# A change to a kernel

A Trainium2 kernel in raw Bass. Each change is traced through the code before it is run; then its result is given, and at the end why.

## The inputs

The reference program's inputs, by name, type and shape:

~~~text
x: float32 [4, 1024, 256]
ctx_1024: float32 [4, 77, 256]
L0_xattn_W: float32 [256, 256]
L0_xattn_b: float32 [256]
L0_ffn_w_router: float32 [256, 8]
L0_ffn_w1: float32 [8, 256, 1024]
L0_ffn_b1: float32 [8, 1024]
L0_ffn_w2: float32 [8, 1024, 256]
L0_ffn_b2: float32 [8, 256]
L1_xattn_Wk: float32 [256, 256]
L1_xattn_Wv: float32 [256, 256]
L1_xattn_bv: float32 [256]
L1_xattn_Wq: float32 [256, 256]
L1_xattn_bq: float32 [256]
L1_xattn_Wo: float32 [256, 256]
L1_xattn_bo: float32 [256]
L1_ffn_w_gate: float32 [1024, 256]
L1_ffn_w_up: float32 [1024, 256]
L1_ffn_w_down: float32 [256, 1024]
~~~

## The kernel

This version passes the check below. Parts that the changes do not touch are left out, as marked.

~~~python
from contextlib import ExitStack
import concourse.bass as bass
from concourse import mybir
ALU = mybir.AluOpType
ACT = mybir.ActivationFunctionType
AX = mybir.AxisListType
F32 = mybir.dt.float32
F16 = mybir.dt.float16
# ... lines 9 to 14 stand in the diff
E, TOP, H = 8, 2, 1024
KD, KH = D // P, H // P
TOK = B * S
ST, TJ = 2, 4
TILES = TOK // P
# ... lines 20 to 25 stand in the diff
STAGES = 4
MAGIC = 1.5 * 2.0 ** 23
class Order:
    def __init__(self, eng, sem):
        self.eng, self.sem, self.n = eng, sem, 0
    def did(self, instruction):
        self.n += 1
        instruction.then_inc(self.sem, 1)
    def sync(self):
        if self.n:
            self.eng.wait_ge(self.sem, self.n)
    def clear(self):
        self.sync()
        self.eng.sem_clear(self.sem)
        self.n = 0
# ... lines 41 to 49 stand in the diff
            return stack.enter_context(nc.sbuf_tensor(name, shape, dt))
        def sem(name):
            return keep.enter_context(nc.semaphore(name))
        def pair(name):
            return [sem(f"{name}{s}") for s in range(ST)]
        def pair_sb(name, shape, dt, stack):
            return [sb(f"{name}{s}", shape, dt, stack) for s in range(ST)]
        ps = keep.enter_context(nc.psum_tensor("ps", [P, 8, 512], F32))
        ident = sb("ident", [P, P], F32)
        ident16 = sb("ident16", [P, P], F16)
        identb = sb("identb", [P, P], BF16)
        ones = sb("ones", [P, P], F32)
        onesb = sb("onesb", [P, P], BF16)
        before = sb("before", [P, P], BF16)
        iota8 = sb("iota8", [P, E], F32)
        magic = sb("magic", [P, 1], F32)
        wr_sb = sb("wr_sb", [P, KD, E], F32)
        ctx_sb = sb("ctx_sb", [M, B, D], F32)
        g0 = sb("g0", [P, KD, B * M], F32)
        c0 = sb("c0", [1, B * M], F32)
        g1 = sb("g1", [P, KD, B * M], F32)
# ... lines 71 to 86 stand in the diff
        s12 = ExitStack()
        w1h = sb("w1h", [P, E * KD, H], F16, s12)
        w1l = sb("w1l", [P, E * KD, H], F16, s12)
        w2h = sb("w2h", [P, E * KH, D], F16, s12)
# ... lines 91 to 113 left out
        s1 = ExitStack()
        xa = pair_sb("xa", [P, TJ, D], F32, s1)
        xn = pair_sb("xn", [P, TJ, D], F32, s1)
# ... lines 117 to 123 stand in the diff
        nt = pair_sb("nt", [P, 5, TJ], F32, s1)
        nmax = pair_sb("nmax", [P, TJ], F32, s1)
        esum = pair_sb("esum", [P, TJ], F32, s1)
        rinv = pair_sb("rinv", [P, TJ], F32, s1)
        pe_ = pair_sb("pe_", [P, TJ, E], F32, s1)
        top = pair_sb("top", [P, TJ, E], F32, s1)
        topi = pair_sb("topi", [P, TJ, E], U32, s1)
        ex2 = pair_sb("ex2", [P, TJ * TOP], F32, s1)
        hot = pair_sb("hot", [P, TJ * TOP, E], F32, s1)
        picks = pair_sb("picks", [P, TJ, E], BF16, s1)
        pri = pair_sb("pri", [P, TJ, E], BF16, s1)
# ... lines 135 to 159 stand in the diff
        by = sb("by", [P, 2, D], F32, s2)
        b2_sb = sb("b2_sb", [P, E, D], F32, s2)
# ... lines 162 to 170 stand in the diff
        wdT = sb("wdT", [P, KH, D], BF16, s3)
        xc = pair_sb("xc", [P, TJ, D], F32, s3)
        xn3 = pair_sb("xn3", [P, TJ, D], F32, s3)
        xT3 = pair_sb("xT3", [P, KD, TJ * P], F32, s3)
# ... lines 175 to 195 left out
        consts_made, pool_order, vec_order = sem("consts_made"), sem("pool_order"), sem("vec_order")
        ctx_in_sem, weights_in = sem("ctx_loaded"), sem("weights_loaded")
        setup_mm, setup_out, act_order = sem("setup_mm"), sem("setup_out"), sem("act_order")
        stage_full, high_done, low_done = (
            [sem(f"{name}{n}") for n in range(STAGES)] for name in ("stage_full", "high_done", "low_done"))
        x_in, ln1, xT1_mm, xT1, score_mm, score_max, probs = (
            pair(n) for n in ("x_in", "ln1", "xT1_mm", "xT1", "score_mm", "score_max", "probs"))
        probsT_mm, probsT, attn_mm, x1_made, x1_out, ln2 = (
            pair(n) for n in ("probsT_mm", "probsT", "attn_mm", "x1_made", "x1_out", "ln2"))
        xT2_mm, xT2, logit_mm, logit_max, gates, picked, rank_mm, placed, rows_sent = (
            pair(n) for n in ("xT2_mm", "xT2", "logit_mm", "logit_max", "gates", "picked", "rank_mm",
# ... lines 207 to 224 stand in the diff
                              "xq_made", "xqT_mm", "xqT_made"))
        gate_mm, up_mm, relu_made, relu2_made, h_made, h_scale, h_round, hq_made, down_mm = (
            sem(n) for n in ("gate_mm", "up_mm", "relu_made", "relu2_made", "h_made", "h_scale", "h_round", "hq_made",
                             "down_mm"))
        hqT_made = pair("hqT_made")
        xo_made, out_done, hq_seen = sem("xo_made"), pair("out_done"), sem("hq_seen")
# ... lines 231 to 245 left out
        def phase1(unit, loop, start=None):
            if start:
                start()
            with loop(0, B - 1) as b:
                unit((b, 0), (b, 1), (b + 1, 0))
# ... lines 251 to 256 stand in the diff
            def nth(u, b=0):
                return (b + u // ST, u % ST) if not isinstance(b, int) or 0 <= b * ST + u < B * ST else None
# ... lines 259 to 270 left out
        def block_rows(rows_ap, row):
            return rows_ap[bass.ds(row, BLK), :].rearrange("(h p) c -> p h c", p=P)
# ... lines 273 to 281 left out
        block = keep.enter_context(nc.Block())
        def pads(eng, experts):
            eng.wait_ge(zeros_made, 1)
            eng.wait_ge(pads_placed, 1)
            for e in experts:
                row = eng.value_load(pad_row[0:1, e:e + 1], min_val=0, max_val=E * REGION - BLK)
                eng.dma_start(block_rows(sent, row), zrow[:]).then_inc(pads_sent, 16)
        @block.sync
        def _(sp):
            for s in range(ST):
                sp.sem_inc(x1_out[s], 16)
            for n in range(STAGES):
                sp.sem_inc(low_done[n], 1)
            sp.dma_start(ctx_sb[:], ctx_in.rearrange("b m d -> m b d")).then_inc(ctx_in_sem, 16)
            for dst, src in ((w0_sb, w0), (wk_sb, wk), (wq_sb, wq), (wv_sb, wv), (wo_sb, wo), (wr_sb, wr)):
                sp.dma_start(dst[:], src.rearrange("(k p) d -> p k d", p=P)).then_inc(weights_in, 16)
# ... lines 298 to 308 left out
            def load_x(b, s):
                sp.wait_ge(x1_out[s], 16 * b + 16)
                sp.dma_start(xa[s][:], token_rows(x_rows, b, s)).then_inc(x_in[s], 16)
            def load_piece(b, n):
                e_off, which, half = stage_piece(n)
# ... lines 314 to 318 left out
                sp.dma_start(staged(n, which), src).then_inc(stage_full[n % STAGES], 16)
            def sp_unit(routing, attention, first):
# ... lines 321 to 324 left out
                sp.dma_start(token_rows(x1_rows, b, s), xa[s][:]).then_inc(x1_out[s], 16)
# ... lines 326 to 336 left out
            phase1(sp_unit, sp.Fori, sp_start)
            for s in range(ST):
# ... lines 339 to 365 stand in the diff
                sp.wait_ge(xo_made, tile_no(b, s, TJ - 1) + 1)
                sp.dma_start(token_rows(out_rows, b, s), xo[s][:]).then_inc(out_done[s], 16)
            def x1_of(b, s):
                sp.dma_start(xe[s][:], token_rows(x1_rows, b, s)).then_inc(x1_in[s], 16)
# ... lines 370 to 372 left out
            def turned_hidden(t, j):
                sp.wait_ge(hq_made, t + 1)
                sp.sem_inc(hq_seen, 1)
                sp.dma_start_transpose(out=hqT[j % 2][:], in_=hq[j % 2][:]).then_inc(hqT_made[j % 2], 16)
            def sp_unit(b, s, before_, second, first, prep):
                for j in range(TJ):
                    turned_hidden(tile_no(b, s, j), j)
                    if j == 0 and prep:
                        sp.wait_ge(x3_made[prep[1]], prep[0])
# ... lines 382 to 386 left out
            for s in range(ST):
                sp.wait_ge(out_done[s], 16 * B + 16)
        @block.gpsimd
        def _(pool):
# ... lines 391 to 400 left out
            g.affine_select(out=ident[:], in_=ident[:], compare_op=ALU.not_equal, fill=1.0,
                            base=0, pattern=[[-1, P]], channel_multiplier=1)
            o.did(g.affine_select(out=before[:], in_=before[:], compare_op=ALU.is_gt, fill=0.0,
                                  base=0, pattern=[[1, P]], channel_multiplier=-1))
            o.sync()
# ... lines 406 to 415 stand in the diff
            pool.wait_ge(tern_saved, 16 * 3)
            def low_half(b, n):
                e_off, which, half = stage_piece(n)
                at = weight_at(which, half, b * 2 + e_off)
                hi, lo = ((w1h, w1l), (w2h, w2l))[which]
# ... lines 421 to 423 left out
            def send(s, ns):
                for n in ns:
                    g.indirect_dma_start(sent, bass.IndirectOffsetOnAxis(x_slot[s][:, n:n + 1], 0),
# ... lines 427 to 432 stand in the diff
                pool.reg_add(turn[s], turn[s], 1)
                send(s, range(0, TJ * TOP // 2))
                low_half(b, 4 * s + 2)
                low_half(b, 4 * s + 3)
                send(s, range(TJ * TOP // 2, TJ * TOP))
                pool.wait_ge(rows_sent[s], 16 * TJ * TOP * b + 16 * TJ * TOP)
# ... lines 439 to 451 stand in the diff
                o.did(instruction)
                o.sync()
            def newton(b, s, guess, key, done):
                awaited(guess, 1, f"{key}{s}", b, b + 1)
                y, minus_half, t, off = (nt3[s][:, n, :] for n in (1, 2, 3, 4))
                for _ in range(3):
                    step(g.tensor_tensor(t, y, y, ALU.mult))
                    step(g.tensor_tensor(t, t, minus_half, ALU.mult))
                    step(g.tensor_scalar(t, t, 1.5, None, ALU.add))
# ... lines 461 to 516 stand in the diff
        def _(act):
            a = nc.scalar
            BM = B * M
            def out_of(n, dst, src):
                act.wait_ge(setup_mm, n)
                a.activation(dst, src, ACT.Copy).then_inc(setup_out, 1)
# ... lines 523 to 544 left out
            a.activation(c0[:], ps[0:1, 6, 0:BM], ACT.Copy).then_inc(setup_out, 1)
            act.wait_ge(setup_mm, 11)
            a.activation(g1[:], ps[:, 2:4, 0:BM], ACT.Copy, scale=scale)
            a.activation(c1[:], ps[0:1, 7, 0:BM], ACT.Copy, scale=scale).then_inc(setup_out, 1)
            for h in range(2):
                out_of(12 + h, vo[:, 2 * h:2 * h + 2, :], ps[0:M, 4 + h, :].rearrange("p (b n) -> p b n", b=2))
            def high_half(b, n):
                e_off, which, half = stage_piece(n)
                at = weight_at(which, half, b * 2 + e_off)
                act.wait_ge(stage_full[n % STAGES], 16 * (b * (8 // STAGES) + n // STAGES) + 16)
                a.activation((w1h, w2h)[which][:, at, :], staged(n, which), ACT.Copy).then_inc(high_done[n % STAGES], 1)
# ... lines 556 to 604 left out
            def act_start1():
                norm1(0, 0)
                xT1_out(0, 0)
                exps1(0, 0)
                probsT_out(0, 0)
# ... lines 610 to 616 stand in the diff
            with act.Fori(0, NBLK) as n:
                e = act.value_load(block_expert[0:1, bass.ds(n, 1)], min_val=0, max_val=E - 1)
                for c in range(KH):
                    act.wait_ge(hid_mm, KH * n + c + 1)
                    bias = bcols[:, bass.ds(e * KH + (3 * KD + c), 1)]
                    act.wait_ge(tables, 1)
# ... lines 623 to 627 left out
            def xT3_out(b, s):
                act.wait_ge(xT3_mm[s], b + 1)
                a.activation(xT3[s][:], attn_ps, ACT.Copy).then_inc(xT3_made[s], 1)
            def exps3(b, s):
                act.wait_ge(score3_max[s], b + 1)
# ... lines 633 to 681 left out
            phase3(act_unit, act.Fori, act_start)
        @block.vector
        def _(dve):
# ... lines 685 to 691 stand in the diff
                for j in range(TJ):
                    last = v.bn_stats(stat_[:, j, :], src[:, j, :])
                o.did(last)
# ... lines 695 to 714 left out
                v.scalar_tensor_tensor(off, mv_[:, :, 0], -1.0, y, ALU.mult, ALU.mult).then_inc(done, 1)
            def neg_max(dst, src, done):
                v.tensor_reduce(dst[:], src, AX.X, ALU.max, negate=True).then_inc(done, 1)
            def step(instruction):
                o.did(instruction)
                o.sync()
# ... lines 721 to 724 left out
            dve.wait_ge(consts_made, 1)
# ... lines 726 to 732 left out
            def x1(b, s):
# ... lines 734 to 743 left out
                dve.wait_ge(x1_made[s], b + 1)
                row_factors(xa[s], stat[s], mv[s], nt[s], ln2_rstd[s])
# ... lines 746 to 754 stand in the diff
            def picked_experts(b, s):
                dve.wait_ge(gates[s], b + 1)
                o.did(v.reciprocal(rinv[s][:], esum[s][:]))
# ... lines 758 to 763 left out
                o.did(last)
                o.sync()
                for j in range(TJ):
# ... lines 767 to 788 stand in the diff
                ranks = bank_c(s)[:, 64:64 + TJ * E].rearrange("p (j e) -> p j e", j=TJ)
                o.did(v.tensor_tensor(prod[s][:].rearrange("p (j k) e -> p j k e", k=TOP),
                                      hot[s][:].rearrange("p (j k) e -> p j k e", k=TOP),
                                      ranks.unsqueeze(2).to_broadcast([P, TJ, TOP, E]), ALU.mult))
# ... lines 793 to 800 stand in the diff
                second_norm(*routing)
                sent_rows(*routing)
# ... lines 803 to 812 left out
            def ternary_weights():
# ... lines 814 to 816 left out
                for n in range(3):
# ... lines 818 to 820 left out
                    v.tensor_scalar(ternq[n], w, MAGIC, None, ALU.subtract).then_inc(tern_quant, 1)
                    dve.wait_ge(tern_quant, n + 1)
            def dve_start1():
# ... lines 824 to 828 left out
                o.clear()
            phase1(dve_unit1, dve.Fori, dve_start1)
            dve.wait_ge(consts_made, 2)
# ... lines 832 to 873 stand in the diff
                    o.did(v.tensor_copy(hidh[:, c:c + 2, :], hid[:, c:c + 2, :]))
# ... lines 875 to 888 stand in the diff
                    src = ps[:, 5 + k, :].bitcast(BF16)
                    if n < 2:
                        last = v.tensor_copy((wgT, wuT)[n][:, k, :], src)
                    else:
# ... lines 893 to 909 stand in the diff
                step(last)
                for j in range(TJ):
# ... lines 912 to 914 left out
                step(v.tensor_scalar(ve, mv3[s][:, :, 1], LN_EPS, None, ALU.add))
                v.tensor_scalar(minus_half, ve, -0.5, None, ALU.mult)
                step(v.tensor_scalar(t.bitcast(I32), ve.bitcast(I32), 1, None, ALU.logical_shift_right))
# ... lines 918 to 924 stand in the diff
                neg_max(nmax3[s], by_tile(attn_ps[:, 0, :], M), score3_max[s])
            def x3(b, s):
                dve.wait_ge(probs3[s], b + 1)
# ... lines 928 to 948 left out
            def row_integers(b, s):
                o.sync()
                v.tensor_scalar(xq[s][:], xn3[s][:], MAGIC, None, ALU.subtract).then_inc(xq_made[s], 1)
# ... lines 952 to 955 left out
            def x4(b, s, j):
                dve.wait_ge(down_mm, tile_no(b, s, j) + 1)
                v.scalar_tensor_tensor(xo[s][:, j, :], down_ps, hm[s][:, 4, j:j + 1], xc[s][:, j, :],
                                       ALU.mult, ALU.add).then_inc(xo_made, 1)
            def dve_unit(b, s, before_, second, first, prep):
                for j in range(TJ):
# ... lines 962 to 966 left out
                    v.tensor_tensor(hh[j % 2][:], relu[j % 2][:], up_ps, ALU.mult).then_inc(h_made, 1)
# ... lines 968 to 974 left out
                    v.tensor_scalar(fac, inv, 127.0, hfac[s][:, 0, j:j + 1], ALU.mult, ALU.mult).then_inc(h_scale, 1)
# ... lines 976 to 982 left out
                    v.tensor_scalar(hq[j % 2][:], hr[j % 2][:], MAGIC, None, ALU.subtract).then_inc(hq_made, 1)
# ... lines 984 to 990 left out
                        x3(*second)
                        ln4_stats(*second)
# ... lines 993 to 1000 stand in the diff
                x3(0, 0)
                dve.wait_ge(x3_made[0], 1)
                row_factors(xc[0], stat3[0], mv3[0], nt3[0], ln4_rstd[0])
                dve.sem_inc(ln3_guess[0], 1)
                dve.sem_inc(ln4_guess[0], 1)
# ... lines 1006 to 1011 left out
        def _(pe):
            BM = B * M
            for s in range(ST):
                pe.sem_inc(placed[s], 1)
            pe.sem_inc(by_made, 1)
            def mm(out_, lhsT, rhs, first, last):
                return nc.tensor.matmul(out_, lhsT, rhs, start=first, stop=last)
            def tr(out_, in_, identity):
                return nc.tensor.matmul(out_, in_, identity, start=True, stop=True, is_transpose=True)
            pe.wait_ge(consts_made, 1)
# ... lines 1022 to 1027 left out
            tr(ps[:, 6, 0:NROW], bcols_in[:], ident[0:NROW, 0:NROW]).then_inc(setup_mm, 1)
# ... lines 1029 to 1050 left out
            for b in range(B):
                dst = ps[0:M, 4 + b // 2, b % 2 * D:b % 2 * D + D]
# ... lines 1053 to 1059 left out
            mm(ps[:, 7, 0:3], ones[:], tsum[:], True, True).then_inc(tern_total, 1)
# ... lines 1061 to 1066 left out
            def scores(bank, b, xT_, g_, c_):
                at = bass.ds(b * M, M)
                for j in range(TJ):
                    dst = bank[:, j * P:j * P + M]
# ... lines 1071 to 1083 left out
            def turn1(b, s):
                pe.wait_ge(ln1[s], b + 1)
                transposed_tiles(s, xn[s], ident[:], bank_wide(s)).then_inc(xT1_mm[s], 1)
# ... lines 1087 to 1096 left out
            def turn2(b, s):
                pe.wait_ge(ln2[s], b + 1)
                transposed_tiles(s, xn[s], ident[:], bank_wide(s)).then_inc(xT2_mm[s], 1)
# ... lines 1100 to 1106 left out
            def ranks(b, s):
                pe.wait_ge(picked[s], b + 1)
                dst = bank_c(s)[:, 64:64 + TJ * E]
                mm(dst, before[:], picks[s][:].rearrange("p j e -> p (j e)"), True, False)
                mm(dst, onesb[:], pri[s][:].rearrange("p j e -> p (j e)"), False, True).then_inc(rank_mm[s], 1)
# ... lines 1112 to 1125 left out
                turn_probs1(0, 0)
                attend1(0, 0)
# ... lines 1128 to 1148 stand in the diff
                    dst = ps[:, c % 4, 0:BLK]
                    cols = slice(c * P, (c + 1) * P)
# ... lines 1151 to 1161 stand in the diff
                    rows_ = slice(h * P, (h + 1) * P)
                    for c in range(KH):
                        if h == 0 and c % 2 == 0:
                            pe.wait_ge(hid_split, KH // 2 * n + c // 2 + 1)
                        hi = w2h[:, bass.ds(e * KH + c, 1), :].rearrange("p a n -> p (a n)")
                        lo = w2l[:, bass.ds(e * KH + c, 1), :].rearrange("p a n -> p (a n)")
                        mm(dst, hidh[:, c, rows_], hi, c == 0, False)
# ... lines 1169 to 1176 stand in the diff
                    pe.wait_ge(tern_out, n)
                for k in range(KD):
                    for c in range(KH):
                        at = c * D + k * P if n < 2 else k * H + c * P
# ... lines 1181 to 1183 left out
            def turn3(b, s):
                pe.wait_ge(ln3[s], b + 1)
                transposed_tiles(s, xn3[s], ident[:], attn_ps).then_inc(xT3_mm[s], 1)
            def scores3(b, s):
                pe.wait_ge(xT3_made[s], b + 1)
                scores(attn_ps[:, 0, :], b, xT3[s], g1, c1).then_inc(score3_mm[s], 1)
            def turn_probs3(b, s):
                pe.wait_ge(probs3[s], b + 1)
# ... lines 1192 to 1199 left out
            def down(b, s, t, j):
                pe.wait_ge(hqT_made[j % 2], b * (16 * ST * TJ // 2) + (16 * (s * TJ // 2 + j // 2) + 16))
# ... lines 1202 to 1281 left out
~~~

## The check

Each version is built for the chip and then run in the instruction-level simulator with its race detector on. The run must end, and the outputs must be finite and agree with the reference within bounds. A version can fail by a data race, a semaphore race, a deadlock, NaN or inf, wrong values, a read of memory that it has not written, or a refusal by the build. The simulator fills memory that was never written with NaN and refuses most reads of bytes that still belong to an earlier tile.

## Change 1, to the kernel above

~~~diff
--- before.py
+++ after.py
@@ -9,6 +9,7 @@
 BF16 = mybir.dt.bfloat16
 I32 = mybir.dt.int32
 U32 = mybir.dt.uint32
+U16 = mybir.dt.uint16
 P = 128
 B, S, D = 4, 1024, 256
 M = 77
@@ -20,6 +21,10 @@
 BLK = 256
 NBLK = TOK * TOP // BLK + E - 1
 REGION = TOK + BLK
+VOID = E * REGION
+ROW = 2 * D + 2 * E + 2
+UNITS = B * 2
+CELLS = UNITS * E
 NROW = 3 * KD + E * KH
 LN_EPS = 1e-5
 Q_EPS = 1e-5
@@ -41,9 +46,8 @@
 def build(nc, x, ctx_in, w0, b0, wr, w1, b1, w2, b2, wk, wv, bv, wq, bq, wo, bo, wg, wu, wd, out):
     x_rows = x.rearrange("b s d -> (b s) d")
     out_rows = out.rearrange("b s d -> (b s) d")
-    x1_rows = nc.dram_tensor("x1_rows", (TOK, D), F32, kind="Internal").ap()
-    sent = nc.dram_tensor("sent", (E * REGION, 2 * D), F16, kind="Internal").ap()
-    made = nc.dram_tensor("made", (NBLK * BLK, D), F32, kind="Internal").ap()
+    x1_rows = nc.dram_tensor("x1_rows", (TOK + BLK, D), F32, kind="Internal").ap()
+    sent = nc.dram_tensor("sent", (VOID + BLK, ROW), U16, kind="Internal").ap()
     tern_kept = nc.dram_tensor("tern_kept", (3, P, H // P * D), BF16, kind="Internal").ap()
     with ExitStack() as keep:
         def sb(name, shape, dt, stack=keep):
@@ -71,16 +75,15 @@
         c1 = sb("c1", [1, B * M], F32)
         vo = sb("vo", [M, B, D], F32)
         bcols = sb("bcols", [P, NROW], F32)
-        expert = sb("expert", [P, TILES * TOP], F32)
-        weight = sb("weight", [P, TILES * TOP], F32)
-        rank = sb("rank", [P, TILES * TOP], F32)
-        y_slot = sb("y_slot", [P, TILES * TOP], U32)
+        snap = sb("snap", [P, UNITS, E], BF16)
+        token = pair_sb("token", [P, TJ, 1], I32, keep)
         prior = sb("prior", [P, TJ + 1, E], BF16)
-        block_expert = sb("block_expert", [1, NBLK + 1], I32)
-        block_row = sb("block_row", [1, NBLK + 1], I32)
+        block_expert = sb("block_expert", [1, NBLK + ST], I32)
+        block_row = sb("block_row", [1, NBLK + ST], I32)
         pad_row = sb("pad_row", [1, E], I32)
-        bnum = sb("bnum", [1, NBLK + 1], F32)
         prow = sb("prow", [1, E], F32)
+        nth_block = sb("nth_block", [P, 1], F32)
+        cell_expert = sb("cell_expert", [P, UNITS, E], F32)
         tsum = sb("tsum", [P, 3], F32)
         tscale = sb("tscale", [P, 3], F32)
         wmean = sb("wmean", [P, 3], F32)
@@ -117,7 +120,7 @@
         xT = pair_sb("xT", [P, KD, TJ * P], F32, s1)
         pr = pair_sb("pr", [P, TJ, M], F32, s1)
         prT = pair_sb("prT", [M, TJ * P], F32, s1)
-        rows = pair_sb("rows", [P, TJ, 2 * D], F16, s1)
+        rows = pair_sb("rows", [P, TJ, ROW], U16, s1)
         stage = [sb(f"stage{n}", [P, 1024], F32, s1) for n in range(STAGES)]
         stat = pair_sb("stat", [P, TJ, 6], F32, s1)
         mv = pair_sb("mv", [P, TJ, 2], F32, s1)
@@ -135,25 +138,25 @@
         prod = pair_sb("prod", [P, TJ * TOP, E], F32, s1)
         rk2 = pair_sb("rk2", [P, TJ * TOP], F32, s1)
         x_slot = pair_sb("x_slot", [P, TJ * TOP], U32, s1)
-        zrow = sb("zrow", [P, 2, 2 * D], F16, s1)
+        zrow = sb("zrow", [P, 2, ROW], U16, s1)
         s1.close()
         ternb = [sb(f"ternb{n}", [P, H // P * D], BF16, s12)[:] for n in range(3)]
         sb("still_used", [P, 16 * 1024], mybir.dt.uint8, s12)
         st = ExitStack()
         sb("still_sent", [P, 12 * 1024], mybir.dt.uint8, st)
-        cnt = sb("cnt", [P, E], F32, st)
-        nb = sb("nb", [P, E], F32, st)
-        cum = sb("cum", [P, E + 1], F32, st)
-        yhot = sb("yhot", [P, TILES * TOP, E], F32, st)
-        ybase = sb("ybase", [P, TILES * TOP], F32, st)
-        bcmp = sb("bcmp", [1, NBLK + 1, E], F32, st)
-        bcnt = sb("bcnt", [1, NBLK + 1, E], F32, st)
-        bexp = sb("bexp", [1, NBLK + 1], F32, st)
-        bcum = sb("bcum", [1, NBLK + 1], F32, st)
+        cnt = sb("cnt", [P, CELLS], F32, st)
+        nb = sb("nb", [P, E + CELLS], F32, st)
+        fresh = sb("fresh", [P, CELLS], F32, st)
+        upto = sb("upto", [P, CELLS], F32, st)
+        since = sb("since", [P, CELLS], F32, st)
+        cell = sb("cell", [P, CELLS], F32, st)
+        cell2 = sb("cell2", [P, CELLS], F32, st)
+        which = sb("which", [P, 4], F32, st)
         st.close()
         s2 = ExitStack()
-        bx = sb("bx", [P, 2, 2 * D], F16, s2)
-        bxT = sb("bxT", [P, 2 * KD, BLK], F16, s2)
+        bxT = pair_sb("bxT", [P, 2 * KD, BLK], F16, s2)
+        meta = pair_sb("meta", [P, 2, ROW - 2 * D], U16, s2)
+        wcol = pair_sb("wcol", [P, 2], F32, s2)
         hid = sb("hid", [P, KH, BLK], F32, s2)
         hidh = sb("hidh", [P, KH, BLK], F16, s2)
         hidl = sb("hidl", [P, KH, BLK], F16, s2)
@@ -162,9 +165,6 @@
         s2.close()
         s12.close()
         s3 = ExitStack()
-        gy = sb("gy", [P, TJ * TOP, D], F32, s3)
-        y_idx = sb("y_idx", [P, TJ * TOP], U32, s3)
-        y_wt = sb("y_wt", [P, TJ * TOP], F32, s3)
         xe = pair_sb("xe", [P, TJ, D], F32, s3)
         wgT = sb("wgT", [P, KD, H], BF16, s3)
         wuT = sb("wuT", [P, KD, H], BF16, s3)
@@ -207,18 +207,19 @@
                               "placed", "rows_sent"))
         rows_free, ln1_rstd, ln2_rstd = pair("rows_free"), pair("ln1_rstd"), pair("ln2_rstd")
         zeros_made, count_mm, tables, pads_sent = sem("zeros_made"), sem("count_mm"), sem("tables"), sem("pads_sent")
-        y_placed = sem("y_placed")
-        bx_in, bxT_mm, bxT_made = sem("bx_in"), sem("bxT_mm"), sem("bxT_made")
+        bx_in, meta_in = pair("bx_in"), pair("meta_in")
+        cells_made, cells_turned = sem("cells_made"), sem("cells_turned")
         hid_mm, hid_made, hid_split = sem("hid_mm"), sem("hid_made"), sem("hid_split")
         b2_in, by_mm, by_made, by_out = sem("b2_in"), sem("by_mm"), sem("by_made"), sem("by_out")
+        by_seen = sem("by_seen")
         tern_in = [sem(f"tern_in{n}") for n in range(3)]
         pads_placed = sem("pads_placed")
         tern_sum, tern_total, tern_quant, tern_T, tern_out = (
             sem(n) for n in ("tern_sum", "tern_total", "tern_quant", "tern_T", "tern_out"))
         tern_saved, tern_back = sem("tern_saved"), [sem(f"tern_back{n}") for n in range(3)]
-        y_in, pool_order3 = sem("y_in"), sem("pool_order3")
-        x1_in, x2_made, ln3_guess, ln3_rstd, ln3, xT3_mm, xT3_made, score3_mm, score3_max, probs3 = (
-            pair(n) for n in ("x1_in", "x2_made", "ln3_guess", "ln3_rstd", "ln3", "xT3_mm", "xT3_made",
+        pool_order3 = sem("pool_order3")
+        x1_in, ln3_guess, ln3_rstd, ln3, xT3_mm, xT3_made, score3_mm, score3_max, probs3 = (
+            pair(n) for n in ("x1_in", "ln3_guess", "ln3_rstd", "ln3", "xT3_mm", "xT3_made",
                               "score3_mm", "score3_max", "probs3"))
         probsT3_mm, probsT3, attn3_mm, x3_made, ln4_guess, ln4_rstd, ln4, xq_made, xqT_mm, xqT_made = (
             pair(n) for n in ("probsT3_mm", "probsT3", "attn3_mm", "x3_made", "ln4_guess", "ln4_rstd", "ln4",
@@ -251,6 +252,15 @@
                 unit((b, 1), (b + 1, 0), (b + 1, 1))
             unit((B - 1, 0), (B - 1, 1), None)
             unit((B - 1, 1), None, None)
+        def phase2(block, loop):
+            block(0, 0, 0)
+            with loop(0, NBLK // ST) as m:
+                block(m * ST + 1, m, 1)
+                block(m * ST + 2, m + 1, 0)
+        def tail_f32(rows_):
+            return rows_.bitcast(F32)[:, :, rows_.shape[2] // 2 - 1 - E:rows_.shape[2] // 2 - 1]
+        def tail_ids(rows_, dt=I32):
+            return rows_.bitcast(dt)[:, :, rows_.shape[2] // 2 - 1:rows_.shape[2] // 2]
         def phase3(unit, loop, start=None):
             if start:
                 start()
@@ -339,27 +349,32 @@
                 sp.wait_ge(x1_out[s], 16 * B + 16)
                 sp.wait_ge(picked[s], B)
             pads(sp, range(0, E // 2))
+            sp.dma_start(block_rows(sent, VOID), zrow[:]).then_inc(pads_sent, 16)
             for s in range(ST):
                 sp.wait_ge(rows_sent[s], SENT)
             for n in range(STAGES):
                 sp.wait_ge(low_done[n], 8 // STAGES * B + 1)
-            sp.wait_ge(pads_sent, 16 * E)
-            sp.wait_ge(y_placed, 1)
+            sp.wait_ge(pads_sent, 16 * E + 16)
+            sp.wait_ge(tables, 1)
             sp.wait_ge(tern_saved, 16 * 3)
-            def load_block(n):
-                row = sp.value_load(block_row[0:1, bass.ds(n, 1)], min_val=0, max_val=E * REGION - BLK)
-                sp.dma_start(bx[:], block_rows(sent, row)).then_inc(bx_in, 16)
-            load_block(0)
+            def load_block(n, s):
+                row = sp.value_load(block_row[0:1, bass.ds(n, 1)], min_val=0, max_val=VOID)
+                sp.dma_start_transpose(out=bxT[s][:].bitcast(U16), in_=sent[bass.ds(row, BLK), 0:2 * D]).then_inc(bx_in[s], 16)
+                sp.dma_start(meta[s][:], block_rows(sent, row)[:, :, 2 * D:ROW]).then_inc(meta_in[s], 16)
+            for s in range(ST):
+                load_block(s, s)
             sp.dma_start(b2_sb[:].rearrange("p e n -> p (e n)"),
                          b2.rearrange("(a e) n -> a (e n)", a=1).to_broadcast([P, E * D])).then_inc(b2_in, 16)
             for n in range(3):
                 sp.dma_start(ternb[n], tern_kept[n]).then_inc(tern_back[n], 16)
-            with sp.Fori(0, NBLK) as n:
-                sp.wait_ge(bxT_mm, n + 1)
-                load_block(n + 1)
-                sp.wait_ge(by_made, 2 * n + 3)
-                sp.dma_start(block_rows(made, n * BLK), by[:]).then_inc(by_out, 16)
-            sp.wait_ge(by_out, 16 * NBLK + 16)
+            def sp_block(n, m, s):
+                sp.wait_ge(hid_mm, KH * n + KH)
+                sp.wait_ge(by_out, 32 * n + 32)
+                load_block(n + ST, s)
+            phase2(sp_block, sp.Fori)
+            for s in range(ST):
+                sp.wait_ge(bx_in[s], 16 * ((NBLK + 1 - s) // ST + 1))
+                sp.wait_ge(meta_in[s], 16 * ((NBLK + 1 - s) // ST + 1))
             for s in range(ST):
                 sp.dma_start(xe[s][:], token_rows(x1_rows, 0, s)).then_inc(x1_in[s], 16)
             def outputs(b, s):
@@ -406,10 +421,18 @@
             g.tensor_copy(ident16[:], ident[:])
             g.tensor_copy(identb[:], ident[:]).then_inc(consts_made, 1)
             pool.wait_ge(setup_out, 13)
-            g.memset(zrow[:], 0.0).then_inc(zeros_made, 1)
-            g.iota(bnum[:], [[1, NBLK + 1]], base=0, channel_multiplier=0, allow_small_or_imprecise_dtypes=True)
+            o.did(g.memset(zrow[:], 0))
+            o.sync()
+            g.iota(tail_ids(zrow[:]), [[P, 2], [0, 1]], base=TOK, channel_multiplier=1).then_inc(zeros_made, 1)
+            for s in range(ST):
+                g.iota(token[s][:], [[P, TJ], [0, 1]], base=s * TJ * P, channel_multiplier=1)
+            g.iota(nth_block[:], [[0, 1]], base=0, channel_multiplier=1, allow_small_or_imprecise_dtypes=True)
+            g.iota(cell_expert[:], [[0, UNITS], [1, E]], base=0, channel_multiplier=0,
+                   allow_small_or_imprecise_dtypes=True)
             g.iota(prow[:], [[REGION, E]], base=0, channel_multiplier=0, allow_small_or_imprecise_dtypes=True)\
              .then_inc(consts_made, 1)
+            pool.wait_ge(consts_made, 2)
+            o.clear()
             turn = [pool.alloc_register(f"turn{s}") for s in range(ST)]
             for s in range(ST):
                 pool.reg_mov(turn[s], 2)
@@ -427,6 +450,10 @@
                                          rows[s][:, n // TOP, :], None).then_inc(rows_sent[s], 16)
             def pool_unit1(routing, attention, first):
                 b, s = routing
+                o.did(g.tensor_copy(tail_ids(rows[s][:]), token[s][:]))
+                o.sync()
+                o.did(g.tensor_scalar(token[s][:], token[s][:], float(S), None, ALU.add))
+                o.clear()
                 low_half(b, 4 * s)
                 low_half(b, 4 * s + 1)
                 pool.wait_ge(placed[s], b + 2 if isinstance(b, int) else turn[s])
@@ -439,13 +466,23 @@
                 pool.sem_inc(rows_free[s], 1)
             phase1(pool_unit1, pool.Fori)
             o = Order(pool, pool_order3)
-            pool.wait_ge(by_out, 16 * NBLK + 16)
+            for s in range(ST):
+                pool.wait_ge(x1_out[s], 16 * B + 16)
+            def pool_block(n, m, s):
+                pool.wait_ge(meta_in[s], 16 * m + 16)
+                if not isinstance(n, int):
+                    pool.wait_ge(by_out, 32 * n)
+                pool.wait_ge(by_made, 2 * n + 3)
+                pool.sem_inc(by_seen, 1)
+                for h in range(2):
+                    g.indirect_dma_start(x1_rows, bass.IndirectOffsetOnAxis(tail_ids(meta[s][:], U32)[:, h, :], 0),
+                                         by[:, h, :], None, compute_op=ALU.add).then_inc(by_out, 16)
+            phase2(pool_block, pool.Fori)
             counts = {}
             def awaited(signal, step, key, b, nth):
                 pool.wait_ge(signal, step * nth if isinstance(b, int) else counts[key])
                 pool.reg_add(counts[key], counts[key], step)
-            for key, step in [("y_in", 16 * TJ * TOP)] + \
-                    [(f"{n}{s}", 16 if n == "x1" else 1) for n in ("x1", "g3", "g4") for s in range(ST)]:
+            for key, step in [(f"{n}{s}", 1) for n in ("g3", "g4") for s in range(ST)]:
                 counts[key] = pool.alloc_register(f"next_{key}")
                 pool.reg_mov(counts[key], step)
             def step(instruction):
@@ -461,56 +498,18 @@
                     step(g.tensor_tensor(y, y, t, ALU.mult))
                 step(g.tensor_tensor(t, y, mv3[s][:, :, 0], ALU.mult))
                 g.tensor_scalar(off, t, -1.0, None, ALU.mult).then_inc(done, 1)
-            def places(b, s):
-                at = bass.ds(b * (ST * TJ * TOP) + s * TJ * TOP, TJ * TOP)
-                g.tensor_copy(y_wt[:], weight[:, at])
-                step(g.tensor_copy(y_idx[:], y_slot[:, at]))
-            def gather(ns):
-                for n in ns:
-                    g.indirect_dma_start(gy[:, n, :], None, made,
-                                         bass.IndirectOffsetOnAxis(y_idx[:, n:n + 1], 0)).then_inc(y_in, 16)
-            def weighted(b, s):
-                awaited(y_in, 16 * TJ * TOP, "y_in", b, b * ST + s + 1)
-                weights = y_wt[:].rearrange("p (n o) -> p n o", o=1).broadcast_to([P, TJ * TOP, D])
-                step(g.tensor_tensor(gy[:], gy[:], weights, ALU.mult))
-            def summed(b, s):
-                both = gy[:].rearrange("p (j k) n -> p j k n", k=TOP)
-                step(g.tensor_tensor(both[:, :, 0, :], both[:, :, 0, :], both[:, :, 1, :], ALU.add))
-                awaited(x1_in[s], 16, f"x1{s}", b, b + 1)
-                g.tensor_tensor(xe[s][:], xe[s][:], both[:, :, 0, :], ALU.add).then_inc(x2_made[s], 1)
-            def prepared(b, s):
-                places(b, s)
-                gather(range(TJ * TOP))
-                if (b, s) == (0, 0):
-                    pool.wait_ge(x2_made[s], 1)
-                    for key, step_ in (("y_in", 16 * TJ * TOP), ("x10", 16), ("g30", 1), ("g40", 1)):
-                        pool.reg_add(counts[key], counts[key], step_)
-                    return
-                weighted(b, s)
-                summed(b, s)
-                pool.wait_ge(x2_made[s], b + 1)
             def pool_unit(b, s, before_, second, first, prep):
-                if prep:
-                    places(*prep)
-                    gather(range(0, TJ * TOP // 2))
                 if first:
                     newton(*first, ln3_guess[s], "g3", ln3_rstd[s])
                 if second:
                     newton(*second, ln4_guess[1 - s], "g4", ln4_rstd[1 - s])
-                if prep:
-                    gather(range(TJ * TOP // 2, TJ * TOP))
-                if prep:
-                    weighted(*prep)
-                    summed(*prep)
                 if first or second:
                     o.clear()
             def pool_start():
-                prepared(0, 0)
-                o.clear()
-                prepared(0, 1)
+                pool.wait_ge(ln4_guess[0], 1)
+                for key in ("g30", "g40"):
+                    pool.reg_add(counts[key], counts[key], 1)
                 newton(0, 1, ln3_guess[1], "g3", ln3_rstd[1])
-                o.clear()
-                prepared(1, 0)
                 o.clear()
             phase3(pool_unit, pool.Fori, pool_start)
         @block.scalar
@@ -610,7 +609,6 @@
                 norm1(0, 1)
             phase1(act_unit1, act.Fori, act_start1)
             pads(act, range(E // 2, E))
-            act.wait_ge(y_placed, 1)
             act.wait_ge(tables, 1)
             for s in range(ST):
                 act.wait_ge(rows_sent[s], SENT)
@@ -685,7 +683,6 @@
             for s in range(ST):
                 dve.sem_inc(rows_free[s], 1)
                 dve.sem_inc(out_done[s], 16)
-            dve.sem_inc(by_out, 16)
             v = nc.vector
             o = Order(dve, vec_order)
             def row_factors(src, stat_, mv_, nt_, done):
@@ -746,9 +743,10 @@
             def sent_rows(b, s):
                 dve.wait_ge(rows_free[s], b + 1)
                 dve.wait_ge(ln2[s], b + 1)
-                o.did(v.tensor_copy(rows[s][:, :, 0:D], xn[s][:]))
-                o.sync()
-                o.did(v.tensor_tensor(rows[s][:, :, D:2 * D], xn[s][:], rows[s][:, :, 0:D], ALU.subtract))
+                halves = rows[s][:].bitcast(F16)
+                o.did(v.tensor_copy(halves[:, :, 0:D], xn[s][:]))
+                o.sync()
+                o.did(v.tensor_tensor(halves[:, :, D:2 * D], xn[s][:], halves[:, :, 0:D], ALU.subtract))
             def gate_max(b, s):
                 dve.wait_ge(logit_mm[s], b + 1)
                 neg_max(nmax[s], bank_c(s)[:, 0:TJ * E].rearrange("p (j m) -> p j m", j=TJ), logit_max[s])
@@ -767,22 +765,22 @@
                     last = v.max_index(topi[s][:, j, :], top[s][:, j, :], pe_[s][:, j, :])
                 o.did(last)
                 o.sync()
-                at = bass.ds((b * ST + s) * TJ * TOP, TJ * TOP)
-                v.tensor_copy(weight[:, at].rearrange("p (j k) -> p j k", k=TOP), top[s][:, :, 0:TOP])
                 o.did(v.tensor_copy(ex2[s][:].rearrange("p (j k) -> p j k", k=TOP), topi[s][:, :, 0:TOP]))
                 o.sync()
-                v.tensor_copy(expert[:, at], ex2[s][:])
                 o.did(v.tensor_tensor(hot[s][:], iota8[:].unsqueeze(1).to_broadcast([P, TJ * TOP, E]),
                                       ex2[s][:].unsqueeze(2).to_broadcast([P, TJ * TOP, E]), ALU.is_equal))
                 o.sync()
                 pairs = hot[s][:].rearrange("p (j k) e -> p j k e", k=TOP)
                 o.did(v.tensor_tensor(picks[s][:], pairs[:, :, 0, :], pairs[:, :, 1, :], ALU.add))
+                o.sync()
+                o.did(v.tensor_tensor(tail_f32(rows[s][:]), pe_[s][:], picks[s][:], ALU.mult))
                 for j in range(TJ):
                     o.sync()
                     o.did(v.tensor_tensor(prior[:, j + 1, :], prior[:, j, :], picks[s][:, j, :], ALU.add))
                 o.sync()
                 o.did(v.tensor_copy(pri[s][:], prior[:, 0:TJ, :]))
                 o.sync()
+                o.did(v.tensor_copy(snap[:, bass.ds(b * ST + s, 1), :], prior[:, TJ:TJ + 1, :]))
                 v.tensor_copy(prior[:, 0, :], prior[:, TJ, :]).then_inc(picked[s], 1)
             def places(b, s):
                 dve.wait_ge(rank_mm[s], b + 1)
@@ -793,8 +791,6 @@
                 o.sync()
                 o.did(v.tensor_reduce(rk2[s][:], prod[s][:], AX.X, ALU.add))
                 o.sync()
-                at = bass.ds((b * ST + s) * TJ * TOP, TJ * TOP)
-                o.did(v.tensor_copy(rank[:, at], rk2[s][:]))
                 v.scalar_tensor_tensor(x_slot[s][:], ex2[s][:], float(REGION), rk2[s][:], ALU.mult, ALU.add)\
                  .then_inc(placed[s], 1)
             def dve_unit1(routing, attention, first):
@@ -832,42 +828,41 @@
             for n in range(2):
                 dve.wait_ge(low_done[n], 8 // STAGES * B + 1)
             dve.wait_ge(count_mm, 1)
-            step(v.tensor_copy(cnt[:], ps[:, 0, 0:E]))
-            v.tensor_tensor(pad_row[:], prow[:], cnt[0:1, :], ALU.add).then_inc(pads_placed, 1)
-            step(v.tensor_scalar(nb[:], cnt[:], 1.0 / BLK, 0.5 - 0.5 / BLK, ALU.mult, ALU.add))
-            step(v.tensor_scalar(nb[:], nb[:], MAGIC, None, ALU.add))
-            step(v.tensor_scalar(nb[:], nb[:], MAGIC, None, ALU.subtract))
-            step(v.memset(cum[:], 0.0))
-            for e in range(E):
-                step(v.tensor_tensor(cum[:, e + 1:e + 2], cum[:, e:e + 1], nb[:, e:e + 1], ALU.add))
-            step(v.tensor_scalar(bexp[:, 0:1], cum[0:1, E:E + 1], 1.0, None, ALU.subtract))
-            step(v.tensor_scalar(bnum[:], bnum[:], bexp[:, 0:1], None, ALU.min))
-            NB1 = NBLK + 1
-            step(v.tensor_tensor(bcmp[:], cum[0:1, 1:E + 1].unsqueeze(1).to_broadcast([1, NB1, E]),
-                                 bnum[:].unsqueeze(2).to_broadcast([1, NB1, E]), ALU.is_le))
-            v.tensor_reduce(bexp[:], bcmp[:], AX.X, ALU.add)
-            step(v.tensor_tensor(bcnt[:], bcmp[:], nb[0:1, :].unsqueeze(1).to_broadcast([1, NB1, E]), ALU.mult))
-            step(v.tensor_reduce(bcum[:], bcnt[:], AX.X, ALU.add))
-            v.tensor_copy(block_expert[:], bexp[:])
-            step(v.tensor_tensor(bnum[:], bnum[:], bcum[:], ALU.subtract))
-            step(v.tensor_scalar(bnum[:], bnum[:], float(BLK), None, ALU.mult))
-            v.scalar_tensor_tensor(block_row[:], bexp[:], float(REGION), bnum[:], ALU.mult, ALU.add)\
-             .then_inc(tables, 1)
-            NP_ = TILES * TOP
-            step(v.tensor_tensor(yhot[:], iota8[:].unsqueeze(1).to_broadcast([P, NP_, E]),
-                                 expert[:].unsqueeze(2).to_broadcast([P, NP_, E]), ALU.is_equal))
-            step(v.tensor_tensor(yhot[:], yhot[:], cum[:, 0:E].unsqueeze(1).to_broadcast([P, NP_, E]), ALU.mult))
-            step(v.tensor_reduce(ybase[:], yhot[:], AX.X, ALU.add))
-            v.scalar_tensor_tensor(y_slot[:], ybase[:], float(BLK), rank[:], ALU.mult, ALU.add).then_inc(y_placed, 1)
-            dve.wait_ge(y_placed, 1)
-            def transposed_block(n):
-                dve.wait_ge(bxT_mm, n + 1)
-                v.tensor_copy(bxT[:], ps[:, 6, :].bitcast(F16).rearrange("p (c n) -> p c n", c=2 * KD))\
-                 .then_inc(bxT_made, 1)
-            transposed_block(0)
+            step(v.tensor_copy(cnt[:], ps[:, 0, 0:CELLS]))
+            v.tensor_tensor(pad_row[:], prow[:], cnt[0:1, CELLS - E:], ALU.add).then_inc(pads_placed, 1)
+            blocks, known = nb[:, E:], nb[:, 0:CELLS]
+            v.memset(nb[:, 0:E], 0.0)
+            step(v.tensor_scalar(blocks, cnt[:], 1.0 / BLK, 0.5 - 0.5 / BLK, ALU.mult, ALU.add))
+            step(v.tensor_scalar(blocks, blocks, MAGIC, None, ALU.add))
+            step(v.tensor_scalar(blocks, blocks, MAGIC, None, ALU.subtract))
+            step(v.tensor_tensor(fresh[:], blocks, known, ALU.subtract))
+            step(v.tensor_copy(upto[:], fresh[:]))
+            for far in (1, 2, 4, 8, 16, 32):
+                step(v.tensor_copy(since[:], upto[:]))
+                step(v.tensor_tensor(upto[:, far:], since[:, far:], since[:, 0:CELLS - far], ALU.add))
+            step(v.tensor_tensor(since[:], upto[:], fresh[:], ALU.subtract))
+            n = nth_block[:, 0:1]
+            v.tensor_scalar(cell[:], upto[:], n, None, ALU.is_le)
+            step(v.tensor_scalar(cell2[:], since[:], n, None, ALU.is_le))
+            step(v.tensor_tensor(cell[:], cell2[:], cell[:], ALU.subtract))
+            expert_of = cell_expert[:].rearrange("p u e -> p (u e)")
+            step(v.tensor_tensor(cell2[:], cell[:], expert_of, ALU.mult))
+            step(v.tensor_reduce(which[:, 0:1], cell2[:], AX.X, ALU.add))
+            step(v.tensor_tensor(since[:], known, since[:], ALU.subtract))
+            step(v.tensor_tensor(since[:], since[:], cell[:], ALU.mult))
+            step(v.tensor_reduce(which[:, 1:2], since[:], AX.X, ALU.add))
+            step(v.tensor_scalar(which[:, 2:3], n, which[:, 1:2], float(BLK), ALU.add, ALU.mult))
+            step(v.scalar_tensor_tensor(which[:, 1:2], which[:, 0:1], float(REGION), which[:, 2:3], ALU.mult, ALU.add))
+            step(v.tensor_scalar(which[:, 3:4], upto[:, CELLS - 1:], n, float(VOID), ALU.is_le, ALU.mult))
+            step(v.tensor_tensor(which[:, 1:2], which[:, 1:2], which[:, 3:4], ALU.max))
+            v.tensor_scalar(which[:, 1:2], which[:, 1:2], float(VOID), None, ALU.min).then_inc(cells_made, 1)
+            dve.wait_ge(cells_turned, 1)
+            v.tensor_copy(block_expert[:], ps[0:1, 1, 0:NBLK + ST])
+            v.tensor_copy(block_row[:], ps[0:1, 1, P:P + NBLK + ST]).then_inc(tables, 1)
+            dve.wait_ge(tables, 1)
             dve.wait_ge(b2_in, 16)
             o.clear()
-            with dve.Fori(0, NBLK) as n:
+            def dve_block(n, m, s):
                 e = dve.value_load(block_expert[0:1, bass.ds(n, 1)], min_val=0, max_val=E - 1)
                 for c in range(0, KH, 2):
                     dve.wait_ge(hid_made, KH * n + c + 2)
@@ -875,14 +870,18 @@
                     o.sync()
                     v.tensor_tensor(hidl[:, c:c + 2, :], hid[:, c:c + 2, :], hidh[:, c:c + 2, :], ALU.subtract)\
                      .then_inc(hid_split, 1)
-                transposed_block(n + 1)
-                dve.wait_ge(by_out, 16 * n + 16)
+                dve.wait_ge(meta_in[s], 16 * m + 16)
+                o.did(v.tensor_copy(wcol[s][:].unsqueeze(2), tail_f32(meta[s][:])[:, :, bass.ds(e, 1)]))
+                if not isinstance(n, int):
+                    dve.wait_ge(by_out, 32 * n)
                 for h in range(2):
                     dve.wait_ge(by_mm, 2 * n + h + 1)
-                    v.tensor_tensor(by[:, h, :], ps[:, 4 + h, 0:D],
-                                    b2_sb[:, bass.ds(e, 1), :].rearrange("p a n -> p (a n)"), ALU.add)\
-                     .then_inc(by_made, 1)
+                    o.did(v.tensor_tensor(by[:, h, :], ps[:, 4 + h, 0:D],
+                                          b2_sb[:, bass.ds(e, 1), :].rearrange("p a n -> p (a n)"), ALU.add))
+                    o.sync()
+                    v.tensor_scalar(by[:, h, :], by[:, h, :], wcol[s][:, h:h + 1], None, ALU.mult).then_inc(by_made, 1)
                 o.clear()
+            phase2(dve_block, dve.Fori)
             for n in range(3):
                 dve.wait_ge(tern_T, n + 1)
                 for k in range(KD):
@@ -893,17 +892,6 @@
                         last = v.tensor_copy(wdT[:, :, k * P:(k + 1) * P], src.rearrange("p (c n) -> p c n", c=KH))
                 last.then_inc(tern_out, 1)
             o.clear()
-            def first_sum():
-                dve.wait_ge(y_in, 16 * TJ * TOP)
-                dve.wait_ge(x1_in[0], 16)
-                for k in range(TOP):
-                    for j in range(TJ):
-                        n = j * TOP + k
-                        last = v.scalar_tensor_tensor(xe[0][:, j, :], gy[:, n, :], y_wt[:, n:n + 1],
-                                                      xe[0][:, j, :], ALU.mult, ALU.add)
-                    if k < TOP - 1:
-                        step(last)
-                last.then_inc(x2_made[0], 1)
             def stats(src, s, done):
                 for j in range(TJ):
                     last = v.bn_stats(stat3[s][:, j, :], src[:, j, :])
@@ -918,7 +906,7 @@
                 v.tensor_scalar(y.bitcast(I32), t.bitcast(I32), -1.0, float(0x5F3759DF), ALU.mult, ALU.add)\
                  .then_inc(done[s], 1)
             def ln3_stats(b, s):
-                dve.wait_ge(x2_made[s], b + 1)
+                dve.wait_ge(x1_in[s], 16 * b + 16)
                 stats(xe[s], s, ln3_guess)
             def max3(b, s):
                 dve.wait_ge(score3_mm[s], b + 1)
@@ -993,8 +981,7 @@
                 o.sync()
                 o.clear()
             def dve_start():
-                first_sum()
-                dve.wait_ge(x2_made[0], 1)
+                dve.wait_ge(x1_in[0], 16)
                 row_factors(xe[0], stat3[0], mv3[0], nt3[0], ln3_rstd[0])
                 max3(0, 0)
                 ln3_stats(0, 1)
@@ -1128,21 +1115,16 @@
             phase1(pe_unit1, pe.Fori, pe_start1)
             for s in range(ST):
                 pe.wait_ge(placed[s], B + 1)
-            mm(ps[:, 0, 0:E], onesb[:], prior[:, 0, :], True, True).then_inc(count_mm, 1)
+            mm(ps[:, 0, 0:CELLS], onesb[:], snap[:].rearrange("p u e -> p (u e)"), True, True).then_inc(count_mm, 1)
+            pe.wait_ge(cells_made, 1)
+            tr(ps[0:1, 1, 0:P], which[:, 0:1], ident[:])
+            tr(ps[0:1, 1, P:2 * P], which[:, 1:2], ident[:]).then_inc(cells_turned, 1)
             pe.wait_ge(tables, 1)
             for n in range(STAGES):
                 pe.wait_ge(low_done[n], 8 // STAGES * B + 1)
-            def transpose_block(n):
-                pe.wait_ge(bx_in, 16 * n + 16)
-                bank = ps[:, 6, :].bitcast(F16).rearrange("p (c n) -> p c n", c=2 * KD)
-                for h in range(2):
-                    for c in range(2 * KD):
-                        last = tr(bank[:, c, h * P:(h + 1) * P], bx[:, h, c * P:(c + 1) * P], ident16[:])
-                last.then_inc(bxT_mm, 1)
-            transpose_block(0)
-            with pe.Fori(0, NBLK) as n:
+            def pe_block(n, m, s):
                 e = pe.value_load(block_expert[0:1, bass.ds(n, 1)], min_val=0, max_val=E - 1)
-                pe.wait_ge(bxT_made, n + 1)
+                pe.wait_ge(bx_in[s], 16 * m + 16)
                 for c in range(KH):
                     if c >= 4:
                         pe.wait_ge(hid_made, KH * n + c - 3)
@@ -1151,11 +1133,10 @@
                     for k in range(KD):
                         hi = w1h[:, bass.ds(e * KD + k, 1), cols].rearrange("p a n -> p (a n)")
                         lo = w1l[:, bass.ds(e * KD + k, 1), cols].rearrange("p a n -> p (a n)")
-                        mm(dst, hi, bxT[:, k, :], k == 0, False)
-                        mm(dst, hi, bxT[:, KD + k, :], False, False)
-                        last = mm(dst, lo, bxT[:, k, :], False, k == KD - 1)
+                        mm(dst, hi, bxT[s][:, k, :], k == 0, False)
+                        mm(dst, hi, bxT[s][:, KD + k, :], False, False)
+                        last = mm(dst, lo, bxT[s][:, k, :], False, k == KD - 1)
                     last.then_inc(hid_mm, 1)
-                transpose_block(n + 1)
                 pe.wait_ge(by_made, 2 * n + 1)
                 for h in range(2):
                     dst = ps[:, 4 + h, 0:D]
@@ -1169,8 +1150,8 @@
                         mm(dst, hidh[:, c, rows_], lo, False, False)
                         last = mm(dst, hidl[:, c, rows_], hi, False, c == KH - 1)
                     last.then_inc(by_mm, 1)
+            phase2(pe_block, pe.Fori)
             pe.wait_ge(by_made, 2 * NBLK + 1)
-            pe.wait_ge(bxT_made, NBLK + 1)
             for n in range(3):
                 pe.wait_ge(tern_back[n], 16)
                 if n:
~~~

### Trace

1. Hunks in order.
- Constants: U16, VOID = 8·4352 = 34816, ROW = 530, UNITS = 8, CELLS = 64.
- DRAM: `x1_rows` gains 256 rows, `sent` becomes U16 rows of 530 plus 256 void rows, `made` goes.
- SBUF: `snap`, `token`, `nth_block` and `cell_expert` come; `rows` and `zrow` widen; the `st`, `s2` and `s3` sets change.
- Semaphores: `bx_in`/`meta_in` pairs, `cells_made`, `cells_turned` and `by_seen` come; `y_placed`, `y_in`, `x2_made`, `bxT_mm` and `bxT_made` go.
- `phase2`, `tail_f32` and `tail_ids` are new.
- SP: void write, transposing load and meta load.
- Pool: token ids, and an accumulating scatter into `x1_rows`; gathers removed.
- ACT: one wait dropped.
- DVE: weights in the row tail, cell tables, weighted `by`.
- PE: count over 64 columns, two table transposes into bank 1, no block transposes.

2. Trip counts. NBLK = 8192/256 + 7 = 39, and NBLK//ST = 19. `phase2` runs block 0, then pairs (1,2), (3,4) up to (37,38), so 39 blocks. SP loads blocks n+2 up to 40, and the tables have 41 entries. The final waits are 16·21 for s=0 (blocks 0,2,…,40) and 16·20 for s=1 (1,…,39). They agree.

3. Tail views. For `rows`, 530//2−1 = 264, so ids sit at 4-byte word 264 and weights at 256:264; the fp16 halves fill words 0:256. For `meta`, 18//2−1 = 8, giving weights 0:8 and id 8. The source `[:, :, 2 * D:ROW]` has 18 elements. These match.

4. Can Pool's id write hit a row still being sent? The unit waits for `rows_sent[s]` to reach its full count before `sem_inc(rows_free[s], 1)`, and the next id write to that slot comes after it in Pool order. The DVE tail write touches other bytes. `sent_rows` waits on `rows_free`; the place of `picked_experts` after it is partly in left-out lines, though its `gates` wait depends on ln2. Token ids rise by 1024 per b from s·512 + j·128 + p. The body of `token_rows` is left out, so the mapping cannot be confirmed.

5. Tables. `known` is `blocks` shifted by 8 columns with zeros in front. Doubling by 1 to 32 covers 64 cells. For n within [since, upto), `cell` is 1, and the row is expert·4352 + (n + known − since)·256. Past the end, `which[:, 3:4]` is VOID and max then min give 34816; below it, 127·256 = 32512 stays under VOID. Each dependent DVE op comes after a `step` that covers its inputs. Counts in `snap` are at most 32 per partition, exact in bf16.

6. PSUM. PE writes banks 0 and 1; DVE reads bank 0 before `cells_made` and bank 1 before `tables`; PE waits on `tables` before reusing them. The transposes have a [128,1] input and a [1,128] output. fp32 start flags clear bits and not data, so the second one leaves the first one's values intact.

7. Removed `bxT_made` waits: did they protect `hid`? PE's down matmuls of block n wait for `hid_split` up to 4n+4 before any matmul of block n+1, so ACT cannot overwrite `hid` early. `hidh` of n+1 follows `hid_made`, which follows PE's block n+1 matmuls, and the Trainium skill's page "TensorE: Matmul & The Clock Gate" has matmuls complete in program order. Banks 0–3 are free by the same chain.

8. `by` handshake. `by_made` starts at 1 and gains 2 per block: Pool at n=0 waits 3, n=20 waits 43, n=38 waits 79. DVE waits `by_out` ≥ 32n before rewriting `by`; Pool waits the same before the next pair of scatters. SP reloads `meta[s]` after 32n+32. Each `by_out` threshold is the full total of whole blocks' scatters, and Pool issues the next block's pair only after its own wait for that total, so partial increments of two DMAs cannot satisfy it early.

9. Overlays in s1 offsets: rows end at 31168 + 8496 = 39664, under the st base 40960. st takes about 1.8 KiB inside stage 0, which DVE waited for. `bxT` begins at 28672, and its load follows `rows_sent`, `low_done` and `tables`. `hid` reaches past 40960 onto `cnt`, but is written after `tables`. `b2_sb` may reach `zrow`; `pads_sent` at 16·9 closes that (4 + 4 + 1 writes). In s3, `xe` lies over w1h, and SP loads it after `by_out` reached 32·39.

10. The DMA transpose is issued from SP on 2-byte data, 256 rows by 512 columns, into SBUF, with no second transposing stream in phase 2. Nothing conflicts with the DMA page.

11. Accumulating scatter. "DMA: Bandwidth & Descriptors" in the Trainium skill says an accumulate reads its destination and writes it later, and that indices must be unique within one DMA. Within a block, real tokens share one expert and are distinct; pads take TOK + p + 128h. Both halves are disjoint, and consecutive blocks are separated by `pool.wait_ge(by_out, 32 * n)`. Phase 1 writes are covered by `x1_out` at 80. Order and uniqueness hold.

12. Who writes the destination rows before that read? Rows 0..4095 come from `sp.dma_start(token_rows(x1_rows, b, s), xa[s][:])`. Rows 4096..4351 are new with this change. `zrow` goes only to `sent`: through `pads` and `block_rows(sent, VOID)`. No added line writes `x1_rows[TOK:]`, and an unchanged line could not address rows that did not exist before. Pad ids are `base=TOK`, so the scatter reads these rows. Zero weight makes the addend 0, but 0 + NaN is NaN in the pad row. At most 32 blocks could be full, yet all 39 are run, so at least seven blocks are partly or wholly padding on any routing. The read of unwritten DRAM is certain.

13. Does it reach an output? Phase 3 reads `token_rows(x1_rows, b, s)` only, rows below TOK, so outputs stay finite. The failure therefore depends on the simulator objecting to an accumulate's read of its unwritten destination. The check does list such a read as a failure.

14. Phase 3 removal: `ln3_stats` waits on `x1_in[s]`, and `pool_start` waits on `ln4_guess[0]` and advances g30 and g40 by one for unit (0,0), which DVE does by `row_factors`. The counts remain in step.

15. Weighing: tables, handshakes, overlays and semaphore totals close. What remains is the accumulate onto `x1_rows` rows 4096..4351 that nothing fills, met on every schedule in phase 2. The forecast is a read of never-written memory, with a large chance of passing if DMA destinations are not examined.

Verdict before the run: it reads memory that it has not written, or goes out of bounds (chance of passing: 50 in 100).

### Result

The version passed the check. It also gave the right result on a Trainium2 chip.

## Why change 1 passed

A near version deadlocked:

~~~text
DeadlockException: Deadlock detected!
simulate(): machine quiescent with 53 timeline(s) still parked — deadlock:
  core 0 I-2280: parked on SemWait { wait: SyncWait { sync_type: semaphore, id: 121, ant_name: Some("x_in1"), wait_mode: sem_ge_reg, wait_value: None, wait_reg: Some("DVE_tmp_2133") }, receive_overhead_ns: 7 }
  core 0 I-3989: parked on SemWait { wait: SyncWait { sync_type: semaphore, id: 132, ant_name: Some("probs0"), wait_mode: sem_ge_reg, wait_value: None, wait_reg: Some("PE_tmp_3940") }, receive_overhead_ns: 29 }
[cut]
~~~

From that version to this one (the hunks that bear on the fault; 8 others are left out):

~~~diff
--- before.py
+++ after.py
@@ -433,4 +433,5 @@
              .then_inc(consts_made, 1)
             pool.wait_ge(consts_made, 2)
+            o.clear()
             turn = [pool.alloc_register(f"turn{s}") for s in range(ST)]
             for s in range(ST):
~~~

The easiest break was Pool's `Order` count entering the phase 1 loop. `sync` builds `wait_ge(self.sem, self.n)` with a Python number, while `clear` zeroes the semaphore at run time. The new setup line `o.did(g.memset(zrow[:], 0))` and the earlier `affine_select` leave `o.n` at 2 or more. `pool_unit1` is emitted twice in the loop body, once for each `s`, and each copy ends its id update with `o.clear()`; only the first copy's waits would carry the setup count.

The added `o.clear()` after `pool.wait_ge(consts_made, 2)` enters the loop at 0, so the body's first `sync` asks for 1 on every trip.

Without it, that wait asks for at least 3. The first trip meets it. On the second trip the semaphore has been cleared and the `tensor_copy` brings only 1, so Pool parks. `low_half` then stops, so `low_done` stops. Likely SP blocks on it before its next x load: the message shows DVE on `x_in1` and PE on `probs0`, both phase 1 waits with register thresholds. Pool's own line is not in the printed part. The other 8 differing hunks are not printed, so nothing can be said of them here; the printed line alone is enough to park Pool on the second trip. The rule comes from the code: a count baked into a loop body must start where the body's clear leaves it.

The trace in hindsight. Step 12 stands on the printed code, and step 13 says rightly that a failure depends on the simulator objecting to that read. The verdict went wrong: it forecast that the check would reject an accumulating DMA's read of its unwritten destination. The passing version still has this: no printed line fills `x1_rows` from `base=TOK` upward, and the run passed in the simulator and on the chip. Step 13 also explains the right outputs, since printed readers use `token_rows` of real tokens, so a NaN there reaches no output. Step 15 still ranked the fault first. How the simulator treats that read is not shown by the message.

Step 4 visited the Pool unit but looked only at `rows_free`, the tail bytes and the token ids. It never counted `o.n` across `phase1(pool_unit1, pool.Fori)`, though `Order` is printed whole along with both added `o.clear()` lines. Setup leaves at least 2 before the first of those clears; without that clear, the loop body's first wait would ask for at least 3 on every trip, with only 1 available from the second trip on. No step closed that risk. The counts in steps 2, 8 and 9 recount correctly.

To carry over. When a change adds counted waits and a run-time clear inside an emitted loop body, check that the Python count at loop entry equals the count that the body leaves at its end.
